# A change to a kernel

A Trainium2 kernel in raw Bass. Each change is traced through the code before it is run; then its result is given, and at the end why.

## The inputs

The reference program's inputs, by name, type and shape:

~~~text
x: float32 [8, 512, 512]
ctx_768: float32 [8, 77, 384]
L0_xattn_ln1_w: float32 [512]
L0_xattn_ln1_b: float32 [512]
L0_xattn_ln2_w: float32 [384]
L0_xattn_ln2_b: float32 [384]
L0_xattn_ln3_w: float32 [512]
L0_xattn_ln3_b: float32 [512]
L0_xattn_Wq: float32 [512, 512]
L0_xattn_Wkv: float32 [384, 1024]
L0_xattn_Wproj: float32 [512, 512]
L0_xattn_bproj: float32 [512]
L0_xattn_W1: float32 [512, 2048]
L0_xattn_b1: float32 [2048]
L0_xattn_W2: float32 [2048, 512]
L0_xattn_b2: float32 [512]
L1_xattn_ln1_g: float32 [512]
L1_xattn_ln1_b: float32 [512]
L1_xattn_ln2_g: float32 [512]
L1_xattn_ln2_b: float32 [512]
L1_xattn_ln3_g: float32 [512]
L1_xattn_ln3_b: float32 [512]
L1_xattn_sa_wq: float32 [512, 512]
L1_xattn_sa_bq: float32 [512]
L1_xattn_sa_wk: float32 [512, 512]
L1_xattn_sa_bk: float32 [512]
L1_xattn_sa_wv: float32 [512, 512]
L1_xattn_sa_bv: float32 [512]
L1_xattn_sa_wo: float32 [512, 512]
L1_xattn_sa_bo: float32 [512]
L1_xattn_ca_wq: float32 [512, 512]
L1_xattn_ca_bq: float32 [512]
L1_xattn_ca_wk: float32 [512, 384]
L1_xattn_ca_bk: float32 [512]
L1_xattn_ca_wv: float32 [512, 384]
L1_xattn_ca_bv: float32 [512]
L1_xattn_ca_wo: float32 [512, 512]
L1_xattn_ca_bo: float32 [512]
L1_xattn_mlp_w1: float32 [2048, 512]
L1_xattn_mlp_b1: float32 [2048]
L1_xattn_mlp_w2: float32 [512, 2048]
L1_xattn_mlp_b2: float32 [512]
~~~

## The kernel

This version passes the check below. Parts that the changes do not touch are left out, as marked.

~~~python
from contextlib import ExitStack
import numpy as np
import concourse.bass as bass
from concourse import mybir
F32 = mybir.dt.float32
F32R = mybir.dt.float32r
ACT = mybir.ActivationFunctionType
ALU = mybir.AluOpType
AX = mybir.AxisListType
P = 128
B, S, D = 8, 512, 512
L, CTX = 77, 384
H, HD = 16, 32
HID = 4 * D
KT = D // P
CT = CTX // P
TT = S // P
G = H // 4
# ... lines 19 to 33 left out
    def wait(self, eng, b, k, alone=None):
        v = b * (self.per * self.unit) + (k + 1) * self.unit
        if isinstance(v, int):
            if v > 0:
                eng.wait_ge(self.sem, v)
            return
        eng.wait_ge(self.sem, v)
        if alone is not None:
            eng.sem_inc(alone, 1)
    def up(self, instruction):
        instruction.then_inc(self.sem, self.unit)
class Names:
    pass
class Phase:
    def __init__(self, nc, ctx, name):
        self.nc, self.ctx, self.name, self.sems = nc, ctx, name, []
        self.passed = self.events("passed").sem
# ... lines 51 to 61 left out
def run(eng, pro, body):
    pro()
    body(0, False)
    with eng.Fori(1, B - 1) as b:
        body(b, False)
    body(B - 1, True)
def pairs(eng, pro, body):
# ... lines 69 to 71 left out
    with eng.Fori(1, B // 2 - 1) as i:
        for par in range(2):
            body(i * 2 + par, par, False)
    for par in range(2):
        body(B - 2 + par, par, par == 1)
def exists(b):
    return not isinstance(b, int) or 0 <= b < B
def static(b, value):
    return isinstance(b, int) and b == value
# ... lines 81 to 98 left out
def weight_staging(ph, slots, parts=1):
# ... lines 100 to 103 left out
    wt.full = [ph.events(f"w_full{i}", 1, 16 * parts) for i in range(len(slots))]
# ... lines 105 to 111 left out
def load_weights(sp, wt, first, end):
    for i in range(first, end):
        wt.lo.wait(sp, i - wt.ns, 0)
        at = 0
        for source in wt.chunks[i][0]:
# ... lines 117 to 120 left out
            sp.dma_start(slot, source).then_inc(wt.full[i % wt.ns].sem, 16)
# ... lines 122 to 129 left out
def token_buffers(ph, w, b, pars=1, temps=2, residual=None):
# ... lines 131 to 134 left out
    x.xs = ph.sb("xs", [P, TT, D])
# ... lines 136 to 144 left out
    x.xr = x.xs if residual is None else residual
    loads = 2 if residual is None else 1
    x.full = [ph.events(f"xs_full{t}", loads, 16) for t in range(TT)]
    x.stored = [ph.events(f"stored{t}", 1, 16) for t in range(TT)]
# ... lines 149 to 160 left out
    x.e_res = ph.events("res", TT)
    return x
def token_tiles(x):
    return x.rearrange("(b t p) d -> b t p d", b=B, p=P)
def ln_stats(nc, x, t):
    return nc.vector.bn_stats(x.stats[:, t, :], x.xs[:, t, :])
# ... lines 167 to 174 left out
def ln_normalise(nc, x, t):
    return nc.vector.tensor_scalar(x.xs[:, t, :], x.xs[:, t, :], x.mv[:, t, 0:1], x.rs[:, t:t + 1],
                                   ALU.subtract, ALU.mult)
def ln_transpose(nc, x, bank, c, ident):
    for t in range(TT):
        last = nc.tensor.transpose(bank[:, t * P:(t + 1) * P], x.xs[:, t, c * P:(c + 1) * P], ident)
# ... lines 181 to 193 left out
def feed_forward(nc, name, cst, x_in, x_out, ln_w, ln_b, w1, b1, w2, b2_row):
    with ExitStack() as ctx:
        ph = Phase(nc, ctx, name)
# ... lines 197 to 200 left out
        x_old, x_new = token_tiles(x_in), token_tiles(x_out)
# ... lines 202 to 206 left out
        T_bank, f1_bank, acc = ph.banks("T", 2), ph.banks("f1", 2), ph.banks("acc", 4)
# ... lines 208 to 216 left out
        def _(sp):
            def pro():
                for t in range(TT):
                    x.full[t].up(sp.dma_start(x.xs[:, t, :], x_old[0, t]))
                load_weights(sp, wt, 0, FIRST)
                x.bias_in.up(sp.dma_start(x.bias[:, :], b2_row.partition_broadcast(P)))
            def body(b, par, last):
                if not last:
                    if static(b, 0):
                        x.e_tr.wait(sp, 0, KT - 1)
                    for t in range(TT):
                        x.stored[t].wait(sp, b - 1, 0, ph.passed)
                        x.full[t].up(sp.dma_start(x.xs[:, t, :], x_old[b + 1, t]))
                if static(b, 0):
                    load_weights(sp, wt, FIRST, JT)
                x.e_tr.wait(sp, b if last else b + 1, KT - 1, ph.passed)
                for t in range(TT):
                    x.full[t].up(sp.dma_start(x.xs[:, t, :], x_old[b, t]))
                for t in range(TT):
                    x.e_res.wait(sp, b, t, ph.passed)
                    x.stored[t].up(sp.dma_start(x_new[b, t], x.xs[:, t, :]))
            pairs(sp, pro, body)
            for t in range(TT):
                x.stored[t].wait(sp, B - 1, 0)
        @block.tensor
        def _(pe):
            def T(n, c):
# ... lines 244 to 246 left out
            def F1(b, par, j):
                if static(b, 0):
# ... lines 249 to 257 left out
            def F2(b, j):
                e_gl.wait(pe, b, j)
                for t in range(TT):
                    if j == 0:
                        x.e_res.wait(pe, b, t - TT)
# ... lines 263 to 269 left out
            def pro():
                cst.wait_ident(pe)
                for c in range(KT):
                    T(0, c)
                F1(0, 0, 0)
            def body(b, par, last):
                for j in range(1, JT):
                    F1(b, par, j)
                    F2(b, j - 1)
                    if 8 <= j < 12 and not last:
                        T(b + 1, j - 8)
# ... lines 281 to 285 left out
        def _(act):
            def gelu(b, j):
# ... lines 288 to 293 left out
                elif j == 1:
# ... lines 295 to 298 left out
            def weights_hi(i):
                wt.full[i % wt.ns].wait(act, i // wt.ns, 0)
# ... lines 301 to 312 left out
            def body(b, par, last):
                for j in range(1, JT):
                    if static(b, 0) and j + 1 < JT:
# ... lines 316 to 323 left out
        def _(dve):
# ... lines 325 to 330 left out
            def stat(n, t):
                x.full[t].wait(dve, n, 0 if static(n, 0) else -1)
                x.e_st.up(ln_stats(nc, x, t))
            def aggregate(n):
                for t in range(TT):
                    x.e_st.wait(dve, n, t, ph.passed)
                    x.e_mv.up(ln_mean(nc, x, t))
            def normalise(n):
                x.e_rs.wait(dve, n, 0)
                for t in range(TT):
                    x.e_xn.up(ln_normalise(nc, x, t))
# ... lines 342 to 344 left out
            def pro():
                cst.wait_cols(dve)
                for t in range(TT):
                    stat(0, t)
                aggregate(0)
                normalise(0)
# ... lines 351 to 355 left out
            def body(b, par, last):
                for j in range(1, JT):
                    if static(b, 0) and j + 1 < JT:
                        weights_lo(j + 1)
                    lo(b, j)
                    if not last:
                        if 1 <= j < 5:
                            stat(b + 1, j - 1)
                        if j == 5:
                            aggregate(b + 1)
                        if j == 6:
                            normalise(b + 1)
# ... lines 368 to 371 left out
                for t in range(TT):
                    x.e_xb.wait(dve, b, t)
                    e_acc.wait(dve, b, t)
                    x.e_res.up(add_out(nc, x, acc[t], t))
            pairs(dve, pro, body)
        @block.gpsimd
        def _(pool):
            def layer_norm(n, par):
                x.e_mv.wait(pool, n, TT - 1, ph.passed)
# ... lines 381 to 385 left out
                    x.e_hh.wait(pool, n, c)
                    x.e_hl.up(ln_lo(nc, x, c, par))
            def pro():
                x.e_power.up(ln_power(nc, x))
                layer_norm(0, 0)
            def body(b, par, last):
                if not last:
                    layer_norm(b + 1, 1 - par)
                if static(b, 0):
                    x.bias_in.wait(pool, 0, 0)
                for t in range(TT):
                    x.full[t].wait(pool, b, 1 if last else 2)
                    x.e_xb.up(add_bias(nc, x, t))
            pairs(pool, pro, body)
def self_attention(nc, name, cst, x_in, x_out, ln_w, ln_b, wq, bq, wk, bk, wv, bv, wo, bo_row):
    with ExitStack() as ctx:
        ph = Phase(nc, ctx, name)
        W = {n: (ph.sb(f"{n}h", [P, KT, D], F32R), ph.sb(f"{n}l", [P, KT, D], F32R)) for n in ("wq", "wk", "wv", "wo")}
        stack = {n: ph.sb(f"stack_{n}", [P, 2, 4, S], F32R) for n in "qk"}
        parts = {n: ph.sb(f"parts_{n}", [P, 2, S], F32R) for n in "qk"}
        Vh, Vl = (ph.sb(n, [P, TT, D], F32R) for n in ("Vh", "Vl"))
        Vbh, Vbl = (ph.sb(n, [P, TT, 4, P], F32R) for n in ("Vbh", "Vbl"))
        Pr = ph.sb("Pr", [P, 2, TT, S])
        PTh, PTl = (ph.sb(n, [P, 2, S], F32R) for n in ("PTh", "PTl"))
        nmax, rsum, rinv = (ph.sb(n, [P, 2, TT]) for n in ("nmax", "rsum", "rinv"))
        bqs = ph.sb("bqs", [P, KT])
        oTh, oTl = ph.sb("oTh", [P, G, S], F32R), ph.sb("oTl", [P, G, S], F32R)
        x = token_buffers(ph, ln_w, ln_b, temps=1)
        x_old, x_new = token_tiles(x_in), token_tiles(x_out)
        wt = weight_staging(ph, [flat(Pr[:, i // 2, 2 * (i % 2):2 * (i % 2) + 2, :]) for i in range(4)])
        for n, w, scale in (("wq", wq, SCALE), ("wk", wk, 1.0), ("wv", wv, 1.0), ("wo", wo, 1.0)):
            add_matrix(wt, w, *W[n], scale)
        QK_CHUNKS, V_CHUNKS, CHUNKS = 4, 6, 8
        TILES = H * TT
        pj, s_bank, t_bank, o_bank = ph.banks("pj", 2), ph.banks("s", 3), ph.banks("t", 2), ph.banks("o", 1)[0]
        e_zero = ph.events("v_zero", 2)
        e_bqs = ph.events("bqs_set")
        e_v = ph.events("v", TT)
        e_vh, e_vl = ph.events("vh", TT), ph.events("vl", TT)
        e_vb = ph.events("vb", 2 * H)
        e_qk = ph.events("qk", 2 * G)
        e_qkh, e_qkl = ph.events("qkh", 2 * G), ph.events("qkl", 2 * G)
        e_stack = {n: ph.events(f"stack_{n}", G, 16 * 8) for n in "qk"}
        e_s = ph.events("s", TILES)
        e_mx = ph.events("mx", TILES)
        e_ex = ph.events("ex", TILES)
        e_ri = ph.events("ri", TILES // 2)
        e_pn = ph.events("pn", TILES)
        e_tp = ph.events("tp", TILES)
        e_ph, e_pl = ph.events("ph", TILES), ph.events("pl", TILES)
        e_pv = ph.events("pv", TILES)
        e_oh, e_ol = ph.events("oh", G), ph.events("ol", G)
        e_out = ph.events("out", TT)
# ... lines 439 to 452 stand in the diff
                if steps[-1] == v and kind in actions and exists(b + ahead):
                    actions[kind](b + ahead, *which)
        def tile(b, s):
            return (b, s) if s < TILES else (b + 1, s - TILES)
        block = ctx.enter_context(nc.Block())
        @block.sync
        def _(sp):
            def stacks(b, g):
                for i, n in enumerate("qk"):
                    e_qkl.wait(sp, b, 2 * g + i, ph.passed)
                    e_s.wait(sp, b, 4 * (g - 1) * TT - 1, ph.passed)
                    for j in range(4):
                        src = f32(parts[n][32 * j:32 * j + 32, :, :])
                        for half in range(2):
                            rows = src if n == "k" else src[:, half:half + 1, :].broadcast_to([HD, 2, S])
                            sp.dma_start(f32(stack[n][64 * half:64 * half + 64, g % 2, j, :]), rows)\
                              .then_inc(e_stack[n].sem, 16)
            def store(b):
                for t in range(TT):
                    x.e_res.wait(sp, b, t, ph.passed)
                    x.stored[t].up(sp.dma_start(x_new[b, t], x.xs[:, t, :]))
            def pro():
                for t in range(TT):
                    x.full[t].up(sp.dma_start(x.xs[:, t, :], x_old[0, t]))
                load_weights(sp, wt, 0, CHUNKS)
                x.bias_in.up(sp.dma_start(x.bias[:, :], bo_row.partition_broadcast(P)))
                stacks(0, 0)
            def body(b, last):
                stacks(b, 1)
                if static(b, 0):
                    x.e_tr.wait(sp, 0, KT - 1)
                else:
                    store(b - 1)
                if not last:
                    for t in range(TT):
                        x.stored[t].wait(sp, b - 1, 0, ph.passed)
                        x.full[t].up(sp.dma_start(x.xs[:, t, :], x_old[b + 1, t]))
                stacks(b, 2)
                stacks(b, 3)
                if last:
                    for t in range(TT):
                        x.stored[t].wait(sp, b - 1, 0)
                        x.full[t].up(sp.dma_start(x.xs[:, t, :], x_old[b, t]))
                    store(b)
                else:
                    x.e_tr.wait(sp, b + 1, KT - 1, ph.passed)
                    for t in range(TT):
                        x.full[t].up(sp.dma_start(x.xs[:, t, :], x_old[b, t]))
                    stacks(b + 1, 0)
            run(sp, pro, body)
            for t in range(TT):
                x.stored[t].wait(sp, B - 1, 0)
        @block.tensor
        def _(pe):
            def T(n, c, _=0):
                x.e_xn.wait(pe, n, TT - 1)
                if c < 2:
                    e_qkl.wait(pe, n, c - 2)
                else:
                    x.e_hf.wait(pe, n, c - 2)
                x.e_tr.up(ln_transpose(nc, x, pj[c % 2], c, cst.ident[:, :]))
            def qk(b, g, i, c):
                if c:
                    pass
                elif g == 0:
                    x.e_hl.wait(pe, b, KT - 1)
                elif g == 1:
                    e_vl.wait(pe, b, 2 + i)
                elif g == 2 and not static(b, 0):
                    x.e_res.wait(pe, b - 1, 2 + i)
                else:
                    e_qkl.wait(pe, b, 2 * (g - 1) + i)
                wh, wl = W["w" + "qk"[i]]
                gs = slice(g * P, (g + 1) * P)
                last = product(nc, pj[i][:, :], wh[:, c, gs], wl[:, c, gs], x.hTh[:, 0, c, :], x.hTl[:, 0, c, :],
                               c == 0, c == KT - 1)
                if c == KT - 1:
                    e_qk.up(last)
            def V(b, t, c):
                if c:
                    pass
                elif t < 2:
                    e_qkl.wait(pe, b, t)
                else:
                    e_vl.wait(pe, b, t - 2)
                ts = slice(t * P, (t + 1) * P)
                wh, wl = W["wv"]
                last = product(nc, pj[t % 2][:, :], x.hTh[:, 0, c, ts], x.hTl[:, 0, c, ts], wh[:, c, :], wl[:, c, :],
                               c == 0, c == KT - 1)
                if c == KT - 1:
                    e_v.up(last)
            def scores(b, s):
                h, qt = s // TT, s % TT
                g, j = h // 4, h % 4
                if qt == 0 and j == 0:
                    for n in "qk":
                        e_stack[n].wait(pe, b, g)
                e_ex.wait(pe, b, s_before(s))
                e_s.up(nc.tensor.matmul(s_bank[s % S_BANKS][:, :], stack["q"][:, g % 2, j, qt * P:(qt + 1) * P],
                                        stack["k"][:, g % 2, j, :], start=True, stop=True))
            def P_transposed(b, v):
                h, pair, kp = v // 4, v // 2 % 2, v % 2
                if kp == 0:
                    e_pn.wait(pe, b, v + 1)
                e_pl.wait(pe, b, v - 2)
                for k in range(2):
                    for q in range(2):
                        kt, qt = 2 * kp + k, 2 * pair + q
                        last = nc.tensor.transpose(t_bank[v % 2][:, (2 * k + q) * P:(2 * k + q + 1) * P],
                                                   Pr[:, h % 2, qt, kt * P:(kt + 1) * P], cst.ident[:, :])
                e_tp.up(last)
            def PV(b, v):
                h, pair, kp = v // 4, v // 2 % 2, v % 2
                g, j = h // 4, h % 4
                if v % 16 == 0:
                    e_ol.wait(pe, b, g - 1)
                for k in range(2):
                    kt, cols = 2 * kp + k, slice(2 * k * P, 2 * (k + 1) * P)
                    last = product(nc, o_bank[:, 2 * pair * P:2 * (pair + 1) * P], Vbh[:, kt, j, :], Vbl[:, kt, j, :],
                                   PTh[:, v % 2, cols], PTl[:, v % 2, cols], v % 16 == 0 and k == 0,
                                   v % 16 == 15 and k == 1)
                e_pv.up(last)
            def O(b, t, c):
                if t == 0 and c == 0:
                    e_ol.wait(pe, b, G - 1)
                if c:
                    pass
                elif t >= 2:
                    x.e_res.wait(pe, b, t - 2)
                elif static(b, B - 1):
                    e_qkl.wait(pe, b, 6 + t)
                else:
                    e_qkl.wait(pe, b + 1, 2 + t)
                ts = slice(t * P, (t + 1) * P)
                wh, wl = W["wo"]
                last = product(nc, pj[t % 2][:, :], oTh[:, c, ts], oTl[:, c, ts], wh[:, c, :], wl[:, c, :],
                               c == 0, c == KT - 1)
                if c == KT - 1:
                    e_out.up(last)
            def pro():
                cst.wait_ident(pe)
                for c in range(KT):
                    T(0, c)
                wt.lo.wait(pe, QK_CHUNKS - 1, 0)
                for i in range(2):
                    for c in range(KT):
                        qk(0, 0, i, c)
                wt.lo.wait(pe, V_CHUNKS - 1, 0)
                for t in range(TT):
                    for c in range(KT):
                        V(0, t, c)
                for s in range(LEAD):
                    scores(0, s)
                wt.lo.wait(pe, CHUNKS - 1, 0)
            def body(b, last):
                for v in range(TILES):
                    for (kind, ahead, *which), steps in JOBS:
# ... lines 610 to 622 stand in the diff
                        PV(b, v)
                    for t in range(TT):
                        for c in range(KT):
                            O(b, t, c)
            run(pe, pro, body)
        @block.scalar
        def _(act):
            def qk_hi(b, g, i):
                e_qk.wait(act, b, 2 * g + i)
                e_stack["qk"[i]].wait(act, b, g - 1)
                e_qkh.up(add_hi(nc, parts["qk"[i]][:, 0, :], pj[i][:, :], (bqs if i == 0 else bk)[:, g:g + 1]))
            def v_hi(b, t):
                e_v.wait(act, b, t)
                e_vb.wait(act, b, -1)
                e_vh.up(add_hi(nc, Vh[:, t, :], pj[t % 2][:, :], None))
            def exp(b, s):
                h, qt = s // TT, s % TT
                e_mx.wait(act, b, s)
                e_tp.wait(act, b, (s - 8) // 2 * 2 + 1)
                e_ex.up(nc.scalar.activation(Pr[:, h % 2, qt, :], s_bank[s % S_BANKS][:, :], ACT.Exp,
                                             bias=nmax[:, h % 2, qt:qt + 1], accum_out=rsum[:, h % 2, qt:qt + 1]))
            def p_hi(b, v):
                e_tp.wait(act, b, v)
                e_pv.wait(act, b, v - 2)
                e_ph.up(add_hi(nc, PTh[:, v % 2, :], t_bank[v % 2][:, :], None))
            def o_hi(b, g):
                e_pv.wait(act, b, (4 * g + 4) * TT - 1)
                e_out.wait(act, b, -1)
                e_oh.up(add_hi(nc, oTh[:, g, :], o_bank[:, :], bv[:, g:g + 1]))
            def whole(n, c):
                x.e_tr.wait(act, n, c)
                x.e_hl.wait(act, n, c - x.temps)
                x.e_hf.up(ln_whole(nc, x, pj[c % 2], c))
            def weights_hi(first, end):
                for i in range(first, end):
                    wt.full[i % wt.ns].wait(act, i // wt.ns, 0)
                    wt.hi.up(weight_hi(nc, wt, i))
            def pro():
                cst.wait_cols(act)
                weights_hi(0, QK_CHUNKS)
                for c in range(KT):
                    whole(0, c)
                e_bqs.wait(act, 0, 0)
                for i in range(2):
                    qk_hi(0, 0, i)
                weights_hi(QK_CHUNKS, CHUNKS)
                for t in range(TT):
                    v_hi(0, t)
                for s in range(LEAD):
                    exp(0, s)
            def body(b, last):
                for v in range(TILES):
                    if v == LAG and not static(b, 0):
                        o_hi(b - 1, G - 1)
                    elif v % 16 == LAG and v > LAG:
                        o_hi(b, v // 16 - 1)
                    jobs(b, v, {"qk": qk_hi, "T": whole, "V": v_hi})
                    p_hi(b, v)
                    if not (last and v + LEAD >= TILES):
                        exp(*tile(b, v + LEAD))
# ... lines 683 to 686 left out
        def _(dve):
            def qk_lo(b, g, i):
                e_qkh.wait(dve, b, 2 * g + i)
                n = "qk"[i]
                e_qkl.up(add_lo(nc, parts[n][:, 1, :], parts[n][:, 0, :], pj[i][:, :],
# ... lines 692 to 695 left out
            def maximum(b, s):
                h, qt = s // TT, s % TT
                e_s.wait(dve, b, s)
                e_mx.up(nc.vector.reduce_max(nmax[:, h % 2, qt:qt + 1], s_bank[s % S_BANKS][:, :], AX.X, negate=True))
# ... lines 700 to 703 left out
                    e_ri.up(nc.vector.reciprocal(rinv[:, h % 2, qt - 1:qt + 1], rsum[:, h % 2, qt - 1:qt + 1]))
            def p_lo(b, v):
                e_ph.wait(dve, b, v)
                e_pl.up(add_lo(nc, PTl[:, v % 2, :], PTh[:, v % 2, :], t_bank[v % 2][:, :], None))
            def o_lo(b, g):
                e_oh.wait(dve, b, g)
                e_ol.up(add_lo(nc, oTl[:, g, :], oTh[:, g, :], o_bank[:, :], bv[:, g:g + 1]))
            def stat(n, t):
                x.full[t].wait(dve, n, 0 if static(n, 0) else -1)
                x.e_st.up(ln_stats(nc, x, t))
            def aggregate(n):
                for t in range(TT):
                    x.e_st.wait(dve, n, t, ph.passed)
                    x.e_mv.up(ln_mean(nc, x, t))
            def normalise(n, t):
                x.e_rs.wait(dve, n, 0)
                x.e_xn.up(ln_normalise(nc, x, t))
            def hi(n, c):
                x.e_hf.wait(dve, n, c)
                x.e_hh.up(ln_hi(nc, x, c))
            def weights_lo(first, end):
                for i in range(first, end):
                    wt.hi.wait(dve, i, 0)
                    wt.lo.up(weight_lo(nc, wt, i))
            def add_output(b, t):
                x.e_xb.wait(dve, b, t)
                e_out.wait(dve, b, t)
                x.e_res.up(add_out(nc, x, pj[t % 2], t))
            def pro():
                cst.wait_cols(dve)
                e_bqs.up(nc.vector.tensor_scalar(bqs[:, :], bq, SCALE, None, ALU.mult))
                for t in range(TT):
                    stat(0, t)
                aggregate(0)
                for t in range(TT):
                    normalise(0, t)
                weights_lo(0, QK_CHUNKS)
                for c in range(KT):
                    hi(0, c)
                e_bqs.wait(dve, 0, 0)
                for i in range(2):
                    qk_lo(0, 0, i)
                weights_lo(QK_CHUNKS, CHUNKS)
                for t in range(TT):
                    v_lo(0, t)
                for s in range(LEAD):
                    maximum(0, s)
                    if s:
                        inverse(0, s - 1)
            def body(b, last):
                for v in range(TILES):
                    if v == LAG and not static(b, 0):
                        o_lo(b - 1, G - 1)
# ... lines 757 to 771 stand in the diff
                if last:
                    o_lo(b, G - 1)
                    for t in range(TT):
                        add_output(b, t)
            run(dve, pro, body)
        @block.gpsimd
        def _(pool):
            def normal(b, s):
                h, qt = s // TT, s % TT
                if s % 2 == 0:
                    e_ri.wait(pool, b, s // 2, ph.passed)
                p = Pr[:, h % 2, qt, :]
                e_pn.up(nc.gpsimd.tensor_scalar(p, p, rinv[:, h % 2, qt:qt + 1], 0.0, ALU.mult, ALU.add))
            def lo(n, c):
                x.e_hh.wait(pool, n, c)
                x.e_hl.up(ln_lo(nc, x, c))
            def place_v(b, h):
                j = h % 4
                e_pv.wait(pool, b, (h - 4) * TT + TT - 1, ph.passed)
                if h == 0:
                    e_vl.wait(pool, b, TT - 1, ph.passed)
                for dst, src in ((Vbh, Vh), (Vbl, Vl)):
                    e_vb.up(nc.gpsimd.tensor_copy(dst[:, :, j, HD * j:HD * (j + 1)],
                                                  f32(src[:, :, HD * h:HD * (h + 1)])))
            def pro():
                x.e_power.up(ln_power(nc, x))
                x.e_mv.wait(pool, 0, TT - 1)
                x.e_ve.up(ln_eps(nc, x))
                x.e_power.wait(pool, 0, 0)
                x.e_ve.wait(pool, 0, 0)
                x.e_rs.up(ln_rsqrt(nc, x))
                for z in (Vbh, Vbl):
                    e_zero.up(nc.gpsimd.memset(f32(z[:, :, :, :]), 0.0))
                for c in range(KT):
                    x.e_hh.wait(pool, 0, c)
                    x.e_hl.up(ln_lo(nc, x, c))
                x.bias_in.wait(pool, 0, 0)
                e_zero.wait(pool, 0, 1)
                for h in range(3):
                    place_v(0, h)
                for s in range(LEAD - 2):
                    normal(0, s)
            def body(b, last):
                for v in range(TILES):
                    if v % 4 == 2 and v // 4 + 3 < H:
                        place_v(b, v // 4 + 3)
# ... lines 818 to 824 stand in the diff
                            x.e_rs.up(ln_rsqrt(nc, x))
                        jobs(b, v, {"T": lo})
                        if v >= TILES - 3:
                            place_v(b + 1, v - (TILES - 3))
                    if v in (48, 50, 52, 54):
                        x.full[(v - 48) // 2].wait(pool, b, 1 if last else 2)
                        x.e_xb.up(add_bias(nc, x, (v - 48) // 2))
            run(pool, pro, body)
def context_kv(nc, name, cst, ctx_in, ln, wk, bk, wv, Kh, Kl, V, later):
    with ExitStack() as ctx:
        ph = Phase(nc, ctx, name)
        N = B * L
        x = ph.sb("x", [L, B, CTX])
        cTh, cTl = ph.sb("cTh", [P, CT, N], F32R), ph.sb("cTl", [P, CT, N], F32R)
        tmp = ph.sb("tmp", [P, 2, GL])
        W = [(ph.sb(f"w{n}h", [P, CT, D], F32R), ph.sb(f"w{n}l", [P, CT, D], F32R)) for n in "kv"]
        wt = weight_staging(ph, [ph.sb(f"stage{i}", [P, CT * D]) for i in range(2)])
        for (wh, wl), w in zip(W, (wk, wv)):
            add_matrix(wt, w, wh, wl, rows=CT)
        stats, mv, ve, rs, power = (ph.sb(n, [L, B, k]) for n, k in
                                    (("stats", 6), ("mv", 2), ("ve", 1), ("rs", 1), ("power", 1)))
        banks = ph.banks("bank", 8)
        e_x = ph.events("x", 1, 16)
        e_st, e_mv, e_ve, e_rs, e_pw = (ph.events(n) for n in ("st", "mv", "ve", "rs", "pw"))
        e_xn = ph.events("xn")
        e_t = ph.events("t")
        e_hf = ph.events("hf")
        e_hh = ph.events("hh")
        e_hl = ph.events("hl")
        e_k = ph.events("k")
        e_kh, e_kc = ph.events("kh"), ph.events("kc")
        e_v, e_vc = ph.events("v"), ph.events("vc")
        tiles = [(half, c) for half in range(2) for c in range(CT)]
        keys = [(g, half) for g in range(G) for half in range(2)]
        NT, NK = len(tiles), len(keys)
        block = ctx.enter_context(nc.Block())
        @block.sync
        def _(sp):
            e_x.up(sp.dma_start(x[:, :, :], ctx_in.rearrange("b l d -> l b d")))
            load_weights(sp, wt, 0, 2)
            load_weights(sp, later, 0, len(later.chunks))
        @block.vector
        def _(dve):
            cst.wait_cols(dve)
            e_x.wait(dve, 0, 0)
            if ln:
                for b in range(B):
                    e_st.up(nc.vector.bn_stats(stats[:, b, :], x[:, b, :]))
                for b in range(B):
                    e_st.wait(dve, b, 0)
                    e_mv.up(nc.vector.bn_aggr(mv[:, b, :], stats[:, b, :]))
                e_rs.wait(dve, 0, 0)
                for b in range(B):
                    e_xn.up(nc.vector.tensor_scalar(x[:, b, :], x[:, b, :], mv[:, b, 0:1], rs[:, b, :],
# ... lines 879 to 881 left out
            for u, (half, c) in enumerate(tiles):
# ... lines 883 to 904 left out
        def _(pool):
            if ln:
                e_pw.up(nc.gpsimd.memset(power[:, :, :], -0.5))
                e_mv.wait(pool, B - 1, 0)
# ... lines 909 to 913 left out
        def _(act):
            cst.wait_cols(act)
            wt.full[0].wait(act, 0, 0)
            wt.hi.up(weight_hi(nc, wt, 0))
            for u, (half, c) in enumerate(tiles):
# ... lines 919 to 925 left out
            wt.full[1].wait(act, 0, 0)
            wt.hi.up(weight_hi(nc, wt, 1))
            for u, (g, half) in enumerate(keys):
# ... lines 929 to 931 left out
                if u % 2:
                    i = u // 2
                    later.full[i % later.ns].wait(act, i // later.ns, 0)
                    later.hi.up(weight_hi(nc, later, i))
            for b in range(B):
                e_v.wait(act, b, 0)
                e_vc.up(nc.scalar.activation(V[:, b, :], banks[(NT + NK + b) % 8][0:L, :], ACT.Copy))
        @block.tensor
        def _(pe):
            cst.wait_ident(pe)
            e_x.wait(pe, 0, 0)
            if ln:
                e_xn.wait(pe, B - 1, 0)
            for u, (half, c) in enumerate(tiles):
# ... lines 946 to 957 left out
            for b in range(B):
# ... lines 959 to 964 left out
def cross_attention(nc, name, cst, x_in, x_out, ctx_in, ln_w, ln_b, ctx_ln, wq, bq, wk, bk, wv, bv, wo, bo_row):
    with ExitStack() as ctx:
        ph = Phase(nc, ctx, name)
        Kh, Kl = (ph.sb(n, [P, G, B * L], F32R) for n in ("Kh", "Kl"))
        Vall = ph.sb("Vall", [L, B, D])
# ... lines 970 to 984 left out
        x_old, x_new = token_tiles(x_in), token_tiles(x_out)
        TILES = G * TT
# ... lines 987 to 994 left out
        e_s = ph.events("s", TILES)
        e_mx = ph.events("mx", TILES)
        e_ex = ph.events("ex", TILES)
        e_ri = ph.events("ri", TILES)
        e_pn = ph.events("pn", TILES)
# ... lines 1000 to 1004 left out
        LEAD, LAG, S_BANKS = 8, 2, 2
        JOBS = {1: ("Q", 1, 0), 2: ("Q", 1, 1), 3: ("O", -1, 0), 4: ("O", -1, 1), 5: ("O", -1, 2), 6: ("O", -1, 3),
                8: ("Q", 1, 2), 10: ("Q", 1, 3), 11: ("T", 2, 0), 12: ("T", 2, 1), 13: ("T", 2, 2), 14: ("T", 2, 3)}
        def jobs(b, v, actions):
            if v in JOBS:
                kind, ahead, which = JOBS[v]
                if exists(b + ahead) and kind in actions:
                    actions[kind](b + ahead, which)
        def tile(b, s):
            return (b, s) if s < TILES else (b + 1, s - TILES)
        def has_tile(last, s):
            return s < TILES or not last
        block = ctx.enter_context(nc.Block())
        @block.sync
        def _(sp):
            def load(n, t):
                x.full[t].up(sp.dma_start(x.xs[:, t, :], x_old[n, t]))
            def load_again(b):
                for t in range(TT):
                    x.stored[t].wait(sp, b - 1, 0, ph.passed)
                    xr_full[t].up(sp.dma_start(x.xr[:, t, :], x_old[b, t]))
            def place_k(n, par):
                e_s.wait(sp, n - 2, TILES - 1, ph.passed)
                e_kb.wait(sp, n - 1, 0, ph.passed)
# ... lines 1029 to 1033 left out
            def store(b):
                for t in range(TT):
                    x.e_res.wait(sp, b, t, ph.passed)
                    x.stored[t].up(sp.dma_start(x_new[b, t], x.xr[:, t, :]))
# ... lines 1038 to 1048 left out
            def body(b, par, last):
                if exists(b + 2):
                    x.e_tr.wait(sp, b + 1, KT - 1, ph.passed)
                    for t in range(TT):
                        load(b + 2, t)
                if not static(b, 0):
                    store(b - 1)
# ... lines 1056 to 1059 left out
            store(B - 1)
            for t in range(TT):
                x.stored[t].wait(sp, B - 1, 0)
        @block.tensor
        def _(pe):
            def T(n, c):
# ... lines 1066 to 1071 left out
            def Q(n, g):
                if g < 2:
                    x.e_hl.wait(pe, n, KT - 1)
                elif static(n, 0) or static(n, 1):
                    e_ql.wait(pe, n, g - 2)
                else:
                    x.e_res.wait(pe, n - 2, g)
# ... lines 1079 to 1084 left out
            def scores(b, par, s):
                g, qt = s // TT, s % TT
                if qt == 0:
                    e_ql.wait(pe, b, g)
                if s == 0:
                    e_kb.wait(pe, b, 0)
                e_ex.wait(pe, b, s - S_BANKS)
                qs = slice(qt * P, (qt + 1) * P)
                kh, kl = (k[:, par, g, :, :].rearrange("p j l -> p (j l)") for k in (Kbh, Kbl))
                e_s.up(product(nc, s_bank[s % S_BANKS][:, 0:GL], qTh[:, g, qs], qTl[:, g, qs], kh, kl, True, True))
# ... lines 1095 to 1111 left out
            def O(b, t):
                if t == 0:
                    e_ol.wait(pe, b, G - 1)
                if t >= 2:
                    x.e_res.wait(pe, b, t - 2)
                elif exists(b + 2):
                    e_ql.wait(pe, b + 2, t)
                elif exists(b + 1):
                    e_ql.wait(pe, b + 1, 2 + t)
                else:
                    x.e_res.wait(pe, b - 1, 2 + t)
# ... lines 1123 to 1128 left out
            def pro():
                for c in range(KT):
                    T(0, c)
                for g in range(G):
                    Q(0, g)
                for s in range(LEAD):
                    scores(0, 0, s)
                for c in range(KT):
                    T(1, c)
            def body(b, par, last):
                for v in range(H):
                    jobs(b, v, {"Q": Q, "O": O, "T": T})
                    if has_tile(last, v + LEAD):
                        n, s = tile(b, v + LEAD)
                        scores(n, par if s >= LEAD else 1 - par, s)
# ... lines 1144 to 1146 left out
                    elif not static(b, 0):
                        PV(b - 1, v - LAG + H)
                if last:
                    for h in range(H - LAG, H):
                        PV(b, h)
                    for t in range(TT):
                        O(b, t)
            pairs(pe, pro, body)
        @block.scalar
        def _(act):
# ... lines 1157 to 1180 left out
            def pro():
# ... lines 1182 to 1187 left out
                for s in range(LEAD):
# ... lines 1189 to 1191 left out
            def body(b, par, last):
                for v in range(H):
                    if v == LAG and not static(b, 0):
                        o_hi(b - 1, G - 1)
                    elif v % 4 == LAG and v > LAG:
                        o_hi(b, v // 4 - 1)
                    jobs(b, v, {"Q": q_hi, "T": whole})
                    p_hi(b, v)
                    if has_tile(last, v + LEAD):
                        exp(*tile(b, v + LEAD))
# ... lines 1202 to 1205 left out
        def _(dve):
# ... lines 1207 to 1209 left out
            def maximum(b, s):
                e_s.wait(dve, b, s)
                e_mx.up(nc.vector.reduce_max(nmax[:, s // TT, s % TT, :], s_bank[s % S_BANKS][:, 0:GL]
                                             .rearrange("p (j l) -> p j l", j=4), AX.X, negate=True))
# ... lines 1214 to 1222 left out
            def stat(n, t):
                x.full[t].wait(dve, n, 0)
                x.e_st.up(ln_stats(nc, x, t))
            def aggregate(n):
                for t in range(TT):
                    x.e_st.wait(dve, n, t, ph.passed)
                    x.e_mv.up(ln_mean(nc, x, t))
            def normalise(n, t):
                x.e_rs.wait(dve, n, 0)
                x.e_xn.up(ln_normalise(nc, x, t))
# ... lines 1233 to 1235 left out
            def add_output(b, t):
                x.e_xb.wait(dve, b, t)
                e_out.wait(dve, b, t)
                x.e_res.up(add_out(nc, x, pj[t % 2], t))
            def layer_norm(n):
                for t in range(TT):
                    stat(n, t)
                aggregate(n)
                for t in range(TT):
                    normalise(n, t)
            def pro():
# ... lines 1247 to 1254 left out
                for s in range(LEAD):
                    maximum(0, s)
# ... lines 1257 to 1261 left out
            def body(b, par, last):
                for v in range(H):
                    if v == LAG and not static(b, 0):
                        o_lo(b - 1, G - 1)
                    elif v % 4 == LAG and v > LAG:
                        o_lo(b, v // 4 - 1)
                    jobs(b, v, {"Q": q_lo, "O": add_output, "T": hi})
                    if has_tile(last, v + LEAD):
                        maximum(*tile(b, v + LEAD))
                    p_lo(b, v)
                    if has_tile(last, v + LEAD - 1):
                        inverse(*tile(b, v + LEAD - 1))
                    if exists(b + 2):
                        if 1 <= v < 5:
                            stat(b + 2, v - 1)
                        if v == 5:
                            aggregate(b + 2)
                        if 7 <= v < 11:
                            normalise(b + 2, v - 7)
# ... lines 1281 to 1286 left out
        def _(pool):
            def place_v(n, g, before):
                src = Vall[:, n, P * g:P * (g + 1)].rearrange("p (j d) -> p j d", j=4)
                if before:
                    e_pn.wait(pool, *before, ph.passed)
                e_pv.wait(pool, n - 1, 4 * g + 3, ph.passed)
                e_vb.up(nc.gpsimd.tensor_copy(diagonal(Vbh[0:L, g, :, :]), src))
                e_vb.wait(pool, n, 2 * g, ph.passed)
                e_vb.up(nc.gpsimd.tensor_tensor(diagonal(Vbl[0:L, g, :, :]), src, f32(diagonal(Vbh[0:L, g, :, :])),
                                                ALU.subtract))
                e_vb.wait(pool, n, 2 * g + 1, ph.passed)
            def normal(b, s):
                e_ri.wait(pool, b, s, ph.passed)
# ... lines 1300 to 1302 left out
            def rsqrt(n):
                x.e_mv.wait(pool, n, TT - 1, ph.passed)
# ... lines 1305 to 1313 left out
            def pro():
# ... lines 1315 to 1327 left out
                for s in range(LEAD - 1):
# ... lines 1329 to 1333 left out
            def body(b, par, last):
                for v in range(H):
                    before = None
                    if has_tile(last, v + LEAD - 1):
                        before = tile(b, v + LEAD - 1)
# ... lines 1339 to 1341 left out
                    elif v % 4 == 2 and not last:
# ... lines 1343 to 1347 left out
                    jobs(b, v, {"T": lo})
# ... lines 1349 to 1372 left out
def program(nc, a, out):
    with ExitStack() as ctx:
        cst = Constants(nc, ctx, a["cols"])
        c = cst.col
        x = [a["x"]] + [nc.dram_tensor(f"x_{i}", (B * S, D), F32).ap() for i in range(1, 5)] + [out]
# ... lines 1378 to 1389 left out
def kernel(**inputs):
# ... lines 1391 to 1393 left out
    arrays = {
        "x": v["x"].reshape(B * S, D), "ctx": v["ctx_768"],
        "cols": np.concatenate([v[n].reshape(-1, P).T for n, _ in COLS], axis=1),
# ... lines 1397 to 1399 left out
        "L1_w1": v["L1_mlp_w1"].T, "L1_w2": v["L1_mlp_w2"].T,
    }
    for n in ("sa_wq", "sa_wk", "sa_wv", "sa_wo", "ca_wq", "ca_wk", "ca_wv", "ca_wo"):
        arrays[f"L1_{n}"] = v[f"L1_{n}"].T
# ... lines 1404 to 1407 left out
    out = nc.dram_tensor("out", (B * S, D), F32, kind="ExternalOutput").ap()
    program(nc, aps, out)
    r = run_bass_kernel_spmd(nc, [{f"in_{k}": w for k, w in arrays.items()}], core_ids=[0])
    return r.results[0]["out"].reshape(B, S, D)
~~~

## The check

Each version is built for the chip and then run in the instruction-level simulator with its race detector on. The run must end, and the outputs must be finite and agree with the reference within bounds. A version can fail by a data race, a semaphore race, a deadlock, NaN or inf, wrong values, a read of memory that it has not written, or a refusal by the build. The simulator fills memory that was never written with NaN and refuses most reads of bytes that still belong to an earlier tile. The race detector takes semaphore waits and drains, with what follows from them, as order. Queue order serves between TensorE's matmuls and transposes, except in the row-tile case below; on another engine it does not order a compute instruction's write after an earlier compute instruction's read, whatever the distance. It also counts as data races, when nothing orders them, two engines on one PSUM bank and 32-partition quadrant, reads included; two matmuls from different row tiles of one tiling mode into one bank and quadrant; and two Pool instructions in which different Q7 cores both read or both write the same 16 partitions, the cores being counted from each operand's start partition. A wait on an engine's compute instruction covers its earlier compute instructions. Most reads of SBUF or PSUM bytes last written under another tensor's name are refused, padding included.

## Change 1, to the kernel above

~~~diff
--- before.py
+++ after.py
@@ -439,14 +439,14 @@
         LEAD, LAG, S_BANKS = 6, 2, 3
         def s_before(s):
             return s - S_BANKS if s >= S_BANKS else (-1, -3, -2)[s]
-        JOBS = [(("qk", 0, 1, 0), [0, 1, 2, 2]), (("qk", 0, 1, 1), [2, 3, 4, 5]),
-                (("O", -1, 0), [6, 7, 7, 8]), (("O", -1, 1), [9, 10, 10, 11]),
-                (("O", -1, 2), [12, 13, 13, 14]), (("O", -1, 3), [15, 16, 16, 17]),
-                (("qk", 0, 2, 0), [18, 18, 18, 19]), (("qk", 0, 2, 1), [20, 21, 22, 23]),
-                (("qk", 0, 3, 0), [25, 27, 29, 31]), (("qk", 0, 3, 1), [33, 34, 34, 34]),
-                (("T", 1, 0), [35]), (("T", 1, 1), [37]), (("T", 1, 2), [39]), (("T", 1, 3), [41]),
-                (("qk", 1, 0, 0), [44, 45, 46, 47]), (("qk", 1, 0, 1), [48, 48, 49, 49]),
-                (("V", 1, 0), [50, 50, 50, 51]), (("V", 1, 1), [52, 53, 53, 54]),
+        JOBS = [(("qk", 0, 1, 0), [0, 1, 2, 2]), (("qk", 0, 1, 1), [2, 2, 3, 4]),
+                (("O", -1, 0), [5, 6, 6, 7]), (("O", -1, 1), [7, 8, 8, 9]),
+                (("O", -1, 2), [10, 10, 11, 12]), (("O", -1, 3), [12, 13, 13, 14]),
+                (("qk", 0, 2, 0), [15, 15, 16, 17]), (("qk", 0, 2, 1), [18, 18, 18, 18]),
+                (("qk", 0, 3, 0), [24, 25, 26, 27]), (("qk", 0, 3, 1), [30, 34, 34, 34]),
+                (("T", 1, 0), [36]), (("T", 1, 1), [38]), (("T", 1, 2), [40]), (("T", 1, 3), [42]),
+                (("qk", 1, 0, 0), [44, 45, 46, 46]), (("qk", 1, 0, 1), [47, 48, 49, 49]),
+                (("V", 1, 0), [50, 50, 50, 50]), (("V", 1, 1), [51, 52, 53, 54]),
                 (("V", 1, 2), [55, 56, 56, 57]), (("V", 1, 3), [58, 59, 59, 60])]
         def jobs(b, v, actions):
             for (kind, ahead, *which), steps in JOBS:
@@ -610,13 +610,16 @@
                         for c in range(len(steps)):
                             if steps[c] == v and exists(b + ahead):
                                 {"qk": qk, "O": O, "T": T, "V": V}[kind](b + ahead, *which, c)
-                    if not (last and v + LEAD >= TILES):
+                    ahead = not (last and v + LEAD >= TILES)
+                    if ahead and v + LEAD != TILES:
                         scores(*tile(b, v + LEAD))
                     P_transposed(b, v)
                     if v >= LAG:
                         PV(b, v - LAG)
                     elif not static(b, 0):
                         PV(b - 1, v - LAG + TILES)
+                    if ahead and v + LEAD == TILES:
+                        scores(b + 1, 0)
                 if last:
                     for v in range(TILES - LAG, TILES):
                         e_pl.wait(pe, b, v)
@@ -757,15 +760,18 @@
                     elif v % 16 == LAG and v > LAG:
                         o_lo(b, v // 16 - 1)
                     jobs(b, v, {"qk": qk_lo, "O": add_output, "T": hi, "V": v_lo})
-                    if not (last and v + LEAD >= TILES):
+                    ahead = not (last and v + LEAD >= TILES)
+                    if ahead and v + LEAD != TILES:
                         maximum(*tile(b, v + LEAD))
                     p_lo(b, v)
+                    if ahead and v + LEAD == TILES:
+                        maximum(b + 1, 0)
                     if not (last and v + LEAD - 1 >= TILES):
                         inverse(*tile(b, v + LEAD - 1))
                     if not last:
-                        if v in (20, 22, 24, 26):
-                            stat(b + 1, (v - 20) // 2)
-                        if v == 27:
+                        if 21 <= v < 25:
+                            stat(b + 1, v - 21)
+                        if v == 26:
                             aggregate(b + 1)
                         if 29 <= v < 33:
                             normalise(b + 1, v - 29)
@@ -818,7 +824,7 @@
                     if not (last and v + LEAD - 2 >= TILES):
                         normal(*tile(b, v + LEAD - 2))
                     if not last:
-                        if v == 27:
+                        if v == 26:
                             x.e_mv.wait(pool, b + 1, TT - 1, ph.passed)
                             x.e_ve.up(ln_eps(nc, x))
                             x.e_ve.wait(pool, b + 1, 0)
~~~

### Trace

1. Hunks in order.
 - JOBS: new steps for qk, O, T and V. Touches pj[0..1], e_qk/e_qkl, e_out/e_res, e_tr/e_hf/e_hh/e_hl and e_v/e_vl.
 - PE body: for v = 58 (v+6 = 64), `scores(b + 1, 0)` moves behind P_transposed(58) and PV(56). Touches s_bank[0] and e_s. A local `ahead` is set.
 - DVE body: maximum(b+1,0) moves behind p_lo(58). Touches nmax and e_mx.
 - DVE body: stat at 21..24 and aggregate at 26. Touches x.stats and x.mv.
 - Pool body: eps and rsqrt move from v = 27 to 26. Touches x.ve and x.rs.

2. Name check. PE has `for (kind, ahead, *which), steps in JOBS` and then `ahead = not (last and ...)`. The loop target rebinds `ahead` at each v, before `exists(b + ahead)` reads it, and the boolean is used only after that loop. Every job still has four steps, or one for T, so c runs 0..3.

3. Step order on PE. The other engines act at `steps[-1] == v`. The final steps are qk1: 2, 4; O: 7, 9, 12, 14; qk2: 17, 18; qk3: 27, 34; T: 36, 38, 40, 42; next qk0: 46, 49; V: 50, 54, 57, 60. They rise in list order, so the increment counts keep their order. At v = 2, 7 and 12 two jobs share a step, and list order finishes the first before the second starts, in the other bank.

4. Does each pj bank come free before its next writer?
 - qk(1,0) at v = 0 and qk(1,1) at 2 wait e_vl indices 2 and 3, from the previous body's 57 and 60.
 - O0 at 5 waits `e_qkl.wait(pe, b + 1, 2 + t)`, index 2 of the current batch, from DVE v = 2. O1 at 7 waits index 3, from v = 4.
 - O2 at 10 waits e_res 0 (v = 7). O3 at 12 waits e_res 1 (v = 9).
 - qk(2,0) at 15 waits e_res 2 (v = 12). qk(2,1) at 18 waits e_res 3 (v = 14).
 - qk(3,·) at 24 and 30 wait e_qkl 4 and 5 (v = 17, 18).
 - T0 at 36 and T1 at 38 wait indices 6 and 7. T2 and T3 wait e_hf 0 and 1.
 - Next qk0 at 44 waits `x.e_hl.wait(pe, b, KT - 1)`; qk(0,1) at 47 has `elif g == 0` too.
 - V0 at 50 and V1 at 51 wait e_qkl 0 and 1 (46, 49). V2 at 55 and V3 at 58 wait e_vl 0 and 1 (50, 54).

 Each wait names the last reader of its bank, and each awaited DVE step is earlier than the waiting PE step.

5. Does O0 at v = 5 read oTh/oTl too early? It waits `e_ol.wait(pe, b, G - 1)`. o_lo(b-1,3) runs at DVE v = 2, after PV(b-1,63) at PE v = 1. The next overwrite, o_hi(b,0) at v = 18, waits `e_out.wait(act, b, -1)`, and O3 ends at 14.

6. First trip b = 0: `exists(b + ahead)` drops O, and qk2 takes the e_qkl branch with indices 2 and 3. Last trip b = 7: T, next qk0 and V are dropped. The closing O waits e_qkl 6 and 7, then e_res 0 and 1.

7. Stacks. Scores 16, 32 and 48 are issued at v = 10, 26 and 42. SP needs qk_lo at 2/4, 17/18 and 27/34, all earlier. Before stacks(b,2), SP runs store(b-1), which needs e_res 3 (v = 14), then the loads. stacks(b,2) waits e_s 15, issued at v = 9. qk_hi(b,3,0) at 27 waits stack group 2, whose DMAs depend on nothing later. So parts and stacks keep their guards and no cycle forms.

8. V0 now ends at 50, the step of place_v(b,15). v_hi has `e_vb.wait(act, b, -1)`, so for b+1 all 32 increments of batch b are required. At Pool v = 50 place_v(b,15) comes first and waits PV(47), issued at PE v = 49. Can that form a circle? PE 49 needs ACT, DVE and Pool work no later than their step 49; Pool 49 runs normal(53), needing inverse(53) from DVE 48. So ACT 50 waits on Pool 50, which waits on PE 49, and the chain ends. o_hi(b,2) at ACT 50 precedes v_hi and needs PV(47) as well; PE's PV(48) waits e_ol 2 behind it, without a loop.

9. T moved to even v. Pool now runs normal(40) before lo at v = 36, and that waits inverse(41), DVE v = 36. DVE 36 needs p_lo(36), from ACT p_hi(36), which follows whole(b+1,0). whole(0) waits e_hl at index -1, the previous batch. whole(1) at ACT 38 waits lo(0) at Pool 36. The chain always reaches back. Rewriting hTh is safe: hi waits e_hf, then e_tr, and the transpose follows qk(3,1) at PE 34. The Trainium skill's TensorE page says matmuls complete in program order.

10. LN timing. stat(b+1,0) at 21 waits the load that follows stored(b-1); for n = 1 the value is 32, met by the second load. aggregate at 26 waits e_st. Pool at 26 first runs place_v(9) (PV 23, PE 25) and normal(30), needing inverse(31). On DVE 26, `inverse(*tile(b, v + LEAD - 1))` stands before aggregate, so Pool gets it and then e_mv. DVE 26 needs scores(32) and P_transposed(26), the latter on normal(27), Pool 23. No loop. normalise at 29 waits e_rs; PE T at 36 waits all four e_xn.

11. The moved score. Does PE block? scores(b+1,0) has s_before(0) = -1, so it waits exp(b,63), issued at ACT v = 57. The stack for b+1 group 0 needs e_qkl 0 and 1 (46, 49), and the overwritten slot's scores end at s = 47, issued at 41. P_transposed(58) needs normal(59), Pool 55, from inverse(59) at DVE 54. All are earlier.

12. Does the ring through maximum close? DVE 58: p_lo(58) waits p_hi(58), which waits P_transposed(58) and e_pv 56 from PE. maximum(b+1,0) then waits the score. ACT issues p_hi(58) before exp(b+1,0), which waits e_mx. inverse(63) follows maximum and normal(62) follows that. No member waits on a later one. e_s and e_mx still count s = 0 before s = 1.

13. Did any access at v = 58 lean on the score's old place? P_transposed(58) has its own e_pn 59 and e_pl 56. PV(56) reads PTh/PTl covered by e_pl 56, and Vbh/Vbl covered by e_pn, Pool having placed h = 14 and 15 by v = 50. p_lo(58) overwrites PTl[0] after e_ph 58, behind `e_pv.wait(act, b, v - 2)`, so after PV(56). Writing nmax[0,0] follows exp(63) through e_s. s_bank[0] is rewritten after exp(63), itself behind e_mx 63. The rest of inverse is left out, but the order maximum, inverse stays and p_lo(58) now precedes both.

14. Values: each accumulation keeps c = 0..3 with `c == 0` as start, and the moved tile has the same operands. No operand or allocation is new.

15. Weighing: no fault found. The riskiest new access is v_hi(b+1,0) at step 50 overwriting Vh while place_v(b,15) reads it; `e_vb.wait(act, b, -1)` closes it without a cycle. The moved score is closed by `e_ex.wait(pe, b, s_before(s))`. The forecast is that the version passes.

Verdict before the run: it passes the check (chance of passing: 93 in 100).

### Result

The version passed the check.

## Why change 1 passed

A near version deadlocked:

~~~text
DeadlockException: Deadlock detected!
simulate(): machine quiescent with 25 timeline(s) still parked — deadlock:
  core 0 I-11200: parked on SemWait { wait: SyncWait { sync_type: semaphore, id: 138, ant_name: Some("L1sa_qkl"), wait_mode: sem_ge_reg, wait_value: None, wait_reg: Some("SP_tmp_11197") }, receive_overhead_ns: 0 }
  core 0 I-13008: parked on SemWait { wait: SyncWait { sync_type: semaphore, id: 151, ant_name: Some("L1sa_ol"), wait_mode: sem_ge_reg, wait_value: None, wait_reg: Some("PE_tmp_13005") }, receive_overhead_ns: 29 }
[cut]
~~~

From that version to this one (the hunks that bear on the fault; 7 others are left out):

~~~diff
--- before.py
+++ after.py
@@ -441,7 +441,7 @@
             return s - S_BANKS if s >= S_BANKS else (-1, -3, -2)[s]
         JOBS = [(("qk", 0, 1, 0), [0, 1, 2, 2]), (("qk", 0, 1, 1), [2, 2, 3, 4]),
-                (("O", -1, 0), [5, 6, 6, 7]), (("O", -1, 1), [8, 9, 9, 10]),
-                (("qk", 0, 2, 0), [11, 12, 13, 14]), (("qk", 0, 2, 1), [15, 16, 17, 18]),
-                (("O", -1, 2), [18, 18, 18, 19]), (("O", -1, 3), [20, 21, 22, 23]),
+                (("O", -1, 0), [5, 6, 6, 7]), (("O", -1, 1), [7, 8, 8, 9]),
+                (("O", -1, 2), [10, 10, 11, 12]), (("O", -1, 3), [12, 13, 13, 14]),
+                (("qk", 0, 2, 0), [15, 15, 16, 17]), (("qk", 0, 2, 1), [18, 18, 18, 18]),
                 (("qk", 0, 3, 0), [24, 25, 26, 27]), (("qk", 0, 3, 1), [30, 34, 34, 34]),
                 (("T", 1, 0), [36]), (("T", 1, 1), [38]), (("T", 1, 2), [40]), (("T", 1, 3), [42]),
~~~

The place where the near version broke is the end of the O jobs. ACT's `o_hi(b, 0)` runs at v = 18 and waits `e_out.wait(act, b, -1)`, so all four O tiles of the previous batch must be finished. PE in its own step 18 issues `PV(b, 16)`, which waits `e_ol.wait(pe, b, g - 1)`, that is o_lo(b, 0), which follows o_hi(b, 0). PE therefore has to issue the last O matmul no later than its jobs of v = 18. `(("O", -1, 3), [12, 13, 13, 14])` does so.

The near version had `(("O", -1, 2), [18, 18, 18, 19]), (("O", -1, 3), [20, 21, 22, 23])`. PE stops at PV(16) with the last matmul of O2 and all of O3 still behind it, ACT waits for e_out, and DVE waits for e_oh in o_lo(b, 0), ahead of its `qk_lo` of group 2, i = 1. The message fits: I-13008 is parked on `L1sa_ol`, likely PV(16), and I-11200 on `L1sa_qkl`, likely stacks(b, 2). Batch 0 has no O(-1) jobs, and both parked waits use registers, as in the looped batches. The rule comes from the code: each engine takes its own stream in order.

On a chip. No chip run of this version is shown, and a pass in the simulator leaves that open.

The trace in hindsight. The forecast was right. Step 5 decided it: it sets `o_hi(b,0) at v = 18` against "O3 ends at 14". It treats that as guarding the oTh/oTl overwrite and does not draw the circle through PV(16) and e_ol. Step 15 then ranks the v_hi/place_v pair as riskiest, while the near run shows the O deadline to be one that a similar schedule missed. One sentence is too wide: step 4 closes with "Each wait names the last reader of its bank" and speaks only of DVE steps, but T2 and T3 wait ACT's e_hf, and the next qk0 waits e_hl, raised by Pool, which cannot read PSUM; there the bank's reader, ACT's `whole`, is covered through e_hf and e_hh. The conclusion of step 4 stands. Step 13 leaves out the rest of `inverse`, and step 4's last readers rest partly on helper bodies left out. The result settles in the simulator the doubts about the stacks, the moved score and place_v.

To carry over. When jobs are rescheduled across in-order engines, find for each whole-batch wait such as `e_out.wait(act, b, -1)` the step where it stands, and check that its last producer is issued before the producing engine blocks on what that waiter delivers.
